# A change to a kernel

A Trainium2 kernel in raw Bass. Each change is traced through the code before it is run; then its result is given, and at the end why.

## The inputs

From the reference program:

~~~python
kernel_name = 'mk_flamingo_gated_d1_seqx_r4_0bcec6'
~~~

The reference program's inputs, by name, type and shape:

~~~text
x: float32 [2, 512, 1024]
ctx_4096: float32 [2, 1024, 1024]
g_xattn: float32 [1]
g_ffn: float32 [1]
L0_xattn_x1_scale: float32 [1]
L0_xattn_x1_zp: float32 [1]
L0_xattn_x2_scale: float32 [1]
L0_xattn_x2_zp: float32 [1]
L0_ffn_W_base: float32 [1024, 1024]
L0_ffn_b_base: float32 [1024]
L0_ffn_W_gate: float32 [8, 1024]
L0_ffn_W_thr: float32 [1024]
L0_ffn_b_thr: float32 [1]
L0_ffn_A_w: float32 [8, 16, 1024]
L0_ffn_B_w: float32 [8, 1024, 16]
~~~

## The kernel

This version passes the check below. Parts that the changes do not touch are left out, as marked.

~~~python
from contextlib import ExitStack
import concourse.bass as bass
from concourse import mybir
F32 = mybir.dt.float32
F32R = mybir.dt.float32r
BF16 = mybir.dt.bfloat16
FP16 = mybir.dt.float16
U8 = mybir.dt.uint8
ALU = mybir.AluOpType
ACT = mybir.ActivationFunctionType
AX = mybir.AxisListType
P = 128
CENTRE = 128.0
EPS = 1e-5
SCALING = 2.0
MAX_THRESHOLD = 0.125
def gated_block(nc, x, ctx_in, g_x, g_f, x1_scale, x1_zp, x2_scale, x2_zp,
                W_base, b_base, W_gate, W_thr, b_thr, A_w, B_w, out):
    B, S, D = x.shape
    O = W_base.shape[0]
    E, R, _ = A_w.shape
    assert E * R == P and O == D
    KT = D // P
    MT = S // P
    T = B * MT
    H = 512
    NH = D // H
    KH = KT // NH
    CPH = KT // 2
    CPB = NH * CPH
    G = P + E + 1
    GP = G + G % 2
    WC = GP + O
    NP = 3
    step = -(-WC // (2 * NP)) * 2
    piece = [(i * step, min((i + 1) * step, WC)) for i in range(NP)]
    outp = [(max(GP - a, 0), max(a - GP, 0), b - max(a, GP)) for a, b in piece]
    NS = 6
    NW = 2
    NU = 3
    A1_AFTER = 3
    WH = O // P // NH
    OWN_W = 4
    chunks = [("A", 0), ("gates", 0)] + [("W", o) for o in range(OWN_W)] + [("B", 0)]
    chunks += [("ctx", c) for c in range(CPB, B * CPB)]
    slot_of = {key: n % NS for n, key in enumerate(chunks)}
    turn_of = {key: n // NS + 1 for n, key in enumerate(chunks)}
    early = [("A", 0, 0), ("A", 0, 1), ("gates", 0, 0)] + [("W", o, i) for o in range(2) for i in range(NH)]
    late = [("W", o, i) for o in range(2, O // P) for i in range(NH)] + [("B", 0, 0), ("B", 0, 1)]
    flips = [("q1", t) for t in range(MT)] + [("rows", 0), ("cols", 0, 0), ("cols", 0, 1)] + early
    flips += [("ln", 0, 0), ("ln", 0, 1)] + late[:3]
    for t in range(T):
        if t == A1_AFTER:
            flips += [("rows", 1), ("cols", 1, 0), ("cols", 1, 1)]
        if t == 0:
            flips += late[3:12]
        if t + 1 < T:
            flips += [("ln", t + 1, 0), ("ln", t + 1, 1)]
        flips += [("hw", t, 0)]
        if t == 0:
            flips += late[12:]
    flip_no = {key: n for n, key in enumerate(flips)}
    flip_bank_of, before_in_bank, last_in_bank = {}, {}, {}
    n_alternate = 0
    for n, key in enumerate(flips):
        if key in early:
            i = (5, 0, 7, 6, 5, 0, 6)[early.index(key)]
        elif key in late:
            i = (5, 3, 7, 4, 5, 3, 4, 5, 3, 4, 5, 3, 4, 5)[late.index(key)]
        else:
            i = 6 + n_alternate % 2
            n_alternate += 1
        flip_bank_of[key] = i
        before_in_bank[key] = last_in_bank.get(i)
        last_in_bank[i] = key
    copies = [k for k in flips if k[0] == "q1"]
    col_sums = [k for k in flips if k[0] == "cols"]
    reads = [k for k in flips if k[0] not in ("q1", "cols")]
    split_keys = [k for k in reads if k[0] != "rows"]
    copy_no = {key: n for n, key in enumerate(copies)}
    read_no = {key: n for n, key in enumerate(reads)}
    split_no = {key: n for n, key in enumerate(split_keys)}
    col_adds = [(0, 0, 1), (0, 1, 1), (0, 0, 2), (0, 0, 3), (0, 1, 2), (0, 1, 3)]
    col_adds += [(1, 1, 0), (1, 1, 1), (1, 1, 2), (1, 0, 0), (1, 1, 3), (1, 0, 1), (1, 0, 2), (1, 0, 3)]
    own_col_adds = [(0, 0, 0), (0, 1, 0)]
    es = ExitStack()
    with es:
        def sb(name, shape, dt=F32):
            return es.enter_context(nc.sbuf_tensor(name, shape, dt))
        def sem(name):
            return es.enter_context(nc.semaphore(name))
# ... lines 92 to 110 left out
        mhalf = sb("mhalf", [P, 1])
        prm = sb("prm", [P, 8])
        con = sb("con", [P, 16])
        st = sb("st", [P, T, 2, 6])
# ... lines 115 to 118 left out
        with nc.sbuf_tensor("landing", [P, KT * WC + 2 * O + 4 * D], F32) as landing:
# ... lines 120 to 125 left out
        after_WTl = KT * WC
        own_home = {("ctx", c): landing[:, c * WC + GP:c * WC + GP + 2 * H] for c in range(CPB)}
        own_home["W", OWN_W] = landing[:, after_WTl:after_WTl + D]
        own_home["W", OWN_W + 1] = landing[:, after_WTl + O:after_WTl + O + D]
        own_home["W", OWN_W + 2] = landing[:, after_WTl + 2 * O + D:after_WTl + 2 * O + 2 * D]
        own_home["W", OWN_W + 3] = landing[:, after_WTl + 2 * O + 3 * D:after_WTl + 2 * O + 4 * D]
        def home(key):
            return own_home[key] if key in own_home else ring[:, slot_of[key], :]
        bank = [es.enter_context(nc.psum_tensor(f"bank{i}", [P, H], F32)) for i in range(8)]
        S1, Z1, S2, Z2, GX, GF, BT_ = [prm[:, i:i + 1] for i in range(7)]
        prow = rt[0:1, :]
        ones_row = gt[0:1, :, :].rearrange("p a b -> p (a b)")
# ... lines 138 to 144 left out
        scales_spread = sem("scales_spread")
        scales_copied = sem("scales_copied")
        params_spread = sem("params_spread")
        s_prm = sem("s_prm")
# ... lines 149 to 151 left out
        s_ident = sem("s_ident")
# ... lines 153 to 164 left out
        flipped = sem("flipped")
        flip_hi = sem("flip_hi")
        col_added = sem("col_added")
        flip_read = sem("flip_read")
        q1T_copied = sem("q1T_copied")
        q1_transposed = [sem(f"q1_transposed{m}") for m in range(MT)]
# ... lines 171 to 202 left out
        def _(sp):
            def load_x(t):
                b, m = t // MT, t % MT
                sp.dma_start(xs[:, t, :], x[b, m * P:(m + 1) * P, :]).then_inc(x_loaded[t], 16)
            def load_own(key):
                dst, src = source(key)
                sp.dma_start(dst, src).then_inc(own_loaded[key], 16)
            def load(n):
                key = chunks[n]
                if n >= NS:
# ... lines 213 to 217 left out
                    else:
                        last = (old[0], old[1], 0 if old[0] == "gates" else 1)
                        sp.wait_ge(flipped, flip_no[last] + 1)
                s = slot_of[key]
                if key[0] == "gates":
# ... lines 223 to 227 left out
            def transpose_q1(t):
                m = t % MT
                sp.wait_ge(q1_ready, t + 1)
                if m == 0:
                    sp.wait_ge(prod_ready, NH * MT)
                sp.dma_start(q1T[:, :, m * P:(m + 1) * P], q1[:, t % 2, :], transpose=True).then_inc(q1_transposed[m], 16)
            for t in range(MT):
                load_x(t)
# ... lines 236 to 265 left out
        def arrived(eng, key):
            if key in own_home:
                eng.wait_ge(own_loaded[key], 16)
                return
            eng.wait_ge(slot_loaded[slot_of[key]], 16 * turn_of[key])
# ... lines 271 to 288 left out
        def prod_bank(h, m):
            return ((3, 4, 5, 0), (1, 2, 3, 4))[h][m]
        @block.gpsimd
        def _(pool):
            n_step = [0]
            def link(ins):
                n_step[0] += 1
                ins.then_inc(pool_step, 1)
                pool.wait_ge(pool_step, n_step[0])
            nc.gpsimd.memset(ones_row[:, :], 1.0).then_inc(ones_ready, 1)
            link(nc.gpsimd.memset(idf[:, :], 0.0))
            link(nc.gpsimd.affine_select(out=idf[:, :], in_=idf[:, :], compare_op=ALU.not_equal, fill=1.0,
                                         base=0, pattern=[[-1, P]], channel_multiplier=1))
            nc.gpsimd.tensor_copy(idb[:, :], idf[:, :]).then_inc(s_ident, 1)
            nc.gpsimd.memset(ones_b[:, :], 1.0).then_inc(s_ident, 1)
            nc.gpsimd.memset(ones_h[:, :], 1.0).then_inc(s_ident, 1)
            link(nc.gpsimd.memset(mhalf[:, :], -0.5))
            if GP > G:
                nc.gpsimd.memset(WTh[:, :, G:GP].bitcast(F32), 0.0).then_inc(s_ident, 1)
                nc.gpsimd.memset(WTl[:, :, G:GP].bitcast(F32), 0.0).then_inc(s_ident, 1)
            def ln_coefs(i, t):
                pool.wait_ge(moments[i], 2 * (t + 1))
                ve, y, c, scale, bias = [cf[:, i, t, n:n + 1] for n in range(5)]
                if i == 0:
                    link(nc.gpsimd.tensor_tensor(y, ve, mhalf[:, :], ALU.pow))
                    if t == 0:
                        pool.wait_ge(s_recip, 1)
                    link(nc.gpsimd.tensor_tensor(scale, y, R1, ALU.mult))
                    nc.gpsimd.tensor_scalar(bias, c, scale, Z1, ALU.mult, ALU.add).then_inc(coefs[i], 1)
                else:
                    link(nc.gpsimd.tensor_tensor(scale, ve, mhalf[:, :], ALU.pow))
                    nc.gpsimd.tensor_tensor(bias, c, scale, ALU.mult).then_inc(coefs[i], 1)
            n_add = [0]
            def sum_k(c):
                b, h, k2 = c // CPB, c % CPB // CPH, c % CPH
                pool.wait_ge(q2_ready, c + 1)
                tiles = [q2[:, 2 * k2 + i, h * H:(h + 1) * H] for i in range(2)]
                if k2 == 0:
                    nc.gpsimd.tensor_tensor(colacc[:, h, :], tiles[0], tiles[1], ALU.add).then_inc(col_added, 1)
                    n_add[0] += 1
                else:
                    for tile in tiles:
                        pool.wait_ge(col_added, n_add[0])
                        nc.gpsimd.tensor_tensor(colacc[:, h, :], colacc[:, h, :], tile, ALU.add).then_inc(col_added, 1)
                        n_add[0] += 1
            def add_columns(batch):
                pool.wait_ge(q1_affine, (batch + 1) * MT)
                for b, h, m in [c for c in col_adds if c[0] == batch]:
                    pool.wait_ge(cols_scaled, col_sums.index(("cols", b, h)) + 1)
                    if h == 0:
                        pool.wait_ge(x1_part, b * NH * MT + m + 1)
                    part = xs[:, b * MT + m, h * H:(h + 1) * H]
                    nc.gpsimd.tensor_tensor(part, part, colbc[:, h * H:(h + 1) * H], ALU.add).then_inc(cols_added, 1)
                    if (b, h, m) in ((0, 0, 2), (1, 1, 3)):
                        ln_coefs(1, b * MT)
            def add_bias(t):
                pool.wait_ge(row_added, t + 1)
                nc.gpsimd.tensor_tensor(xs[:, t, :], xs[:, t, :], tb[:, :], ALU.add).then_inc(xb_ready, 1)
            for m in range(MT):
                ln_coefs(0, m)
            add_columns(0)
            ln_coefs(1, 1)
            ln_coefs(1, 2)
            ln_coefs(0, MT)
            ln_coefs(0, MT + 1)
            pool.wait_ge(bias_scaled, 1)
            for t in range(T):
                if t == A1_AFTER:
                    add_columns(1)
                    for m in range(MT + 1, T):
                        ln_coefs(1, m)
                add_bias(t)
                if t == 0:
                    ln_coefs(1, 3)
                    ln_coefs(0, MT + 2)
                if t + 2 == A1_AFTER:
                    ln_coefs(0, MT + 3)
                    for c in range(CPB, CPB + 2):
                        sum_k(c)
                if t + 1 == A1_AFTER:
                    for c in range(CPB + 2, 2 * CPB):
                        sum_k(c)
        @block.scalar
        def _(act):
            for i, p in enumerate((x1_scale, x1_zp, x2_scale, x2_zp)):
                act.dma_start(prow[:, i:i + 1], p.rearrange("(a d) -> a d", a=1)).then_inc(s_scales, 16)
            for i, p in enumerate((g_x, g_f, b_thr)):
                act.dma_start(prow[:, 4 + i:5 + i], p.rearrange("(a d) -> a d", a=1)).then_inc(s_param, 16)
            def affine_q1(t):
                if t >= 2:
                    act.wait_ge(q1_ready, t - 1)
                act.wait_ge(coefs[0], t + 1)
                nc.scalar.activation(q1u[:, t % 2, :], xs[:, t, :], ACT.Identity, bias=cf[:, 0, t, 4:5],
                                     scale=cf[:, 0, t, 3:4]).then_inc(q1_affine, 1)
            def affine_ctx(c):
                arrived(act, ("ctx", c))
                s = home(("ctx", c))
                if c >= NU:
                    act.wait_ge(q2_ready, c - NU + 1)
                nc.scalar.activation(q2u[:, c % NU, :], s, ACT.Identity, bias=Z2, scale=R2).then_inc(ctx_affine, 1)
            def add_row_term(t):
                if t % MT == 0:
                    act.wait_ge(flip_read, read_no["rows", t // MT] + 1)
                act.wait_ge(ln_ready, t + 1)
                nc.scalar.activation(xs[:, t, :], xs[:, t, :], ACT.Identity, bias=rt[:, t:t + 1],
                                     scale=1.0).then_inc(row_added, 1)
            def scale_columns(b, h):
                act.wait_ge(flipped, flip_no["cols", b, h] + 1)
                act.wait_ge(s_const, 1)
                nc.scalar.activation(colbc[:, h * H:(h + 1) * H], bank[flip_bank_of["cols", b, h]][:, :],
                                     ACT.Identity, scale=D1C).then_inc(cols_scaled, 1)
            def split_hi(key):
                act.wait_ge(flipped, flip_no[key] + 1)
                if key[0] == "ln" and key[1] >= 2:
                    act.wait_ge(base_part, NP * (key[1] - 1))
                if key[0] == "hw" and key[1]:
                    act.wait_ge(base_part, NP * key[1])
                src, hi, _ = split_views(key)
                nc.scalar.copy(hi, src).then_inc(flip_hi, 1)
            def normalise(t):
                if t >= NW:
                    act.wait_ge(flipped, flip_no["ln", t - NW, 1] + 1)
                w = work[:, t % NW, :]
                act.wait_ge(coefs[1], t + 1)
                nc.scalar.activation(w, xs[:, t, :], ACT.Identity, bias=cf[:, 1, t, 4:5],
                                     scale=cf[:, 1, t, 3:4]).then_inc(ln_ready, 1)
            def gate_exps(t):
                j = t % 2
                g = bank[3 * j]
                act.wait_ge(g_ready, t + 1)
                act.wait_ge(max_ready, t + 1)
                nc.scalar.activation(gt[:, j, 2:3], g[:, G - 1:G], ACT.Exp, bias=NBT, scale=-1.0).then_inc(exp_ready, 1)
                nc.scalar.activation(gt[:, j, 8:8 + E], g[:, P:P + E], ACT.Exp, bias=gt[:, j, 1:2],
                                     accum_out=gt[:, j, 4:5]).then_inc(exp_ready, 1)
            act.wait_ge(scales_spread, 1)
            nc.scalar.copy(prm[:, 0:4], bank[1][:, 256:260]).then_inc(scales_copied, 1)
            affine_q1(0)
            affine_q1(1)
            act.wait_ge(s_recip, 2)
            affine_ctx(0)
            affine_q1(2)
            affine_ctx(1)
            affine_q1(3)
            affine_ctx(2)
            act.wait_ge(params_spread, 1)
            nc.scalar.copy(prm[:, 4:7], bank[2][:, 0:3]).then_inc(s_prm, 1)
            act.wait_ge(s_prm, 1)
            nc.scalar.activation(TGX, GX, ACT.Tanh).then_inc(s_tanh, 1)
            nc.scalar.activation(TGF, GF, ACT.Tanh).then_inc(s_tanh, 1)
            for c in range(3, CPB):
                affine_ctx(c)
            scale_columns(0, 0)
            scale_columns(0, 1)
            for key in early:
                split_hi(key)
            normalise(0)
            for key in [("ln", 0, 0), ("ln", 0, 1)] + late[:7]:
                split_hi(key)
            normalise(1)
            for key in late[7:10]:
                split_hi(key)
            act.wait_ge(s_bias, 16)
            nc.scalar.activation(tb[:, :], tb[:, :], ACT.Identity, scale=TGF).then_inc(bias_scaled, 1)
            for t in range(T):
                if t + 1 == MT:
                    normalise(MT)
                if t == 0:
                    arrived(act, ("B", 0))
                    act.wait_ge(cols_added, NH * MT - len(own_col_adds))
                    act.wait_ge(x1_part, NH * MT)
                    nc.scalar.activation(colbc[:, :].rearrange("p (j e r) -> p e j r", j=8, e=E),
                                         ring[:, slot_of["B", 0], :].rearrange("p (e j r) -> p e j r", e=E, j=8),
                                         ACT.Identity, scale=SCALING).then_inc(b_regrouped, 1)
                gate_exps(t)
                add_row_term(t)
                if t == 0:
                    for key in late[10:12]:
                        split_hi(key)
                if t + 1 < T:
                    split_hi(("ln", t + 1, 0))
                    split_hi(("ln", t + 1, 1))
                split_hi(("hw", t, 0))
                if t == 0:
                    for key in late[12:]:
                        split_hi(key)
                if t + 2 < T and t + 2 != MT:
                    normalise(t + 2)
                if t + 3 == A1_AFTER:
                    affine_q1(MT)
                    affine_q1(MT + 1)
                    affine_ctx(CPB)
                    affine_ctx(CPB + 1)
                    affine_ctx(CPB + 2)
                if t + 2 == A1_AFTER:
                    affine_q1(MT + 2)
                    affine_q1(MT + 3)
                    affine_ctx(CPB + 3)
                    affine_ctx(CPB + 4)
                if t + 1 == A1_AFTER:
                    affine_ctx(CPB + 5)
                    affine_ctx(CPB + 6)
                    affine_ctx(CPB + 7)
                    scale_columns(1, 0)
                    scale_columns(1, 1)
        @block.vector
        def _(dve):
            n_step = [0]
            def link(ins):
                n_step[0] += 1
                ins.then_inc(dve_step, 1)
                dve.wait_ge(dve_step, n_step[0])
            def step(ins):
                n_step[0] += 1
                ins.then_inc(dve_step, 1)
            def copy_q1T(t):
                m = t % MT
                dve.wait_ge(flipped, flip_no["q1", t] + 1)
                nc.vector.tensor_copy(q1T[:, :, m * P:(m + 1) * P],
                                      bank[flip_bank_of["q1", t]][:, :].bitcast(BF16).rearrange("p (k c) -> p k c", k=KT)
                                      ).then_inc(q1T_copied, 1)
            def half_stats(i, t, h):
                b, m = t // MT, t % MT
                if i == 0:
                    dve.wait_ge(x_loaded[t], 16)
                else:
                    dve.wait_ge(x1_part, (b * NH + h) * MT + m + 1)
                    if (b, h, m) not in own_col_adds:
                        dve.wait_ge(cols_added, col_adds.index((b, h, m)) + 1)
                nc.vector.bn_stats(st[:, t, h, :], xs[:, t, h * H:(h + 1) * H]).then_inc(dve_step, 1)
                n_step[0] += 1
            def ln_moments(i, t, halves=range(NH)):
                for h in halves:
                    half_stats(i, t, h)
                ln_inputs(i, t)
            def ln_inputs(i, t):
                dve.wait_ge(dve_step, n_step[0])
                mean, var = mv[:, i, t, 0:1], mv[:, i, t, 1:2]
                link(nc.vector.bn_aggr(mv[:, i, t, :], st[:, t, :, :].rearrange("p a b -> p (a b)")))
                nc.vector.tensor_scalar(cf[:, i, t, 0:1], var, EPS, None, ALU.add).then_inc(moments[i], 1)
                nc.vector.tensor_scalar(cf[:, i, t, 2:3], mean, -1.0, None, ALU.mult).then_inc(moments[i], 1)
            def round_q1(t):
                dve.wait_ge(q1_affine, t + 1)
                if t >= MT + 2:
                    dve.wait_ge(q1_transposed[t - 2 - MT], 16)
                elif t >= 2:
                    dve.wait_ge(flipped, flip_no["q1", t - 2] + 1)
                nc.vector.tensor_scalar(q1[:, t % 2, :], q1u[:, t % 2, :], -CENTRE, None, ALU.add).then_inc(q1_ready, 1)
            def round_ctx(c):
                b, h, k2 = c // CPB, c % CPB // CPH, c % CPH
                dve.wait_ge(ctx_affine, c + 1)
                q = q2[:, 2 * k2:2 * k2 + 2, h * H:(h + 1) * H]
                if b:
                    dve.wait_ge(prod_ready, NH * MT)
                nc.vector.tensor_scalar(q, q2u[:, c % NU, :].rearrange("p (k n) -> p k n", k=2),
                                        -CENTRE, None, ALU.add).then_inc(q2_ready, 1)
            def row_term(b):
                dve.wait_ge(flipped, flip_no["rows", b] + 1)
                nc.vector.tensor_scalar(rt[:, b * MT:(b + 1) * MT], bank[flip_bank_of["rows", b]][:, 0:MT], RROW, BROW,
                                        ALU.mult, ALU.add).then_inc(flip_read, 1)
            def add_product(b, h, m):
                n = (b * NH + h) * MT + m
                dve.wait_ge(prod_ready, n + 1)
                if h and (b, h, m) not in own_col_adds:
                    dve.wait_ge(cols_added, col_adds.index((b, h, m)) + 1)
                part = xs[:, b * MT + m, h * H:(h + 1) * H]
                nc.vector.scalar_tensor_tensor(out=part, in0=bank[prod_bank(h, m)][:, :], scalar=CA, in1=part,
                                               op0=ALU.mult, op1=ALU.add).then_inc(x1_part, 1)
            def add_column(b, h, m):
                dve.wait_ge(cols_scaled, col_sums.index(("cols", b, h)) + 1)
                if h == 0:
                    dve.wait_ge(x1_part, b * NH * MT + m + 1)
                part = xs[:, b * MT + m, h * H:(h + 1) * H]
                link(nc.vector.tensor_tensor(part, part, colbc[:, h * H:(h + 1) * H], ALU.add))
            def split_lo(key):
                dve.wait_ge(flip_hi, split_no[key] + 1)
                src, hi, lo = split_views(key)
                nc.vector.tensor_tensor(lo, src, hi.bitcast(F32), ALU.subtract).then_inc(flip_read, 1)
            def gate_max(t):
                j = t % 2
                dve.wait_ge(g_ready, t + 1)
                nc.vector.tensor_reduce(gt[:, j, 1:2], bank[3 * j][:, P:P + E], AX.X, ALU.max,
                                        negate=True).then_inc(max_ready, 1)
            def gate_weights(t):
                j = t % 2
# ... lines 573 to 582 left out
                link(nc.vector.tensor_scalar(g[:, 33:34], g[:, 32:33], 0.0, g[:, 32:33], ALU.is_equal, ALU.add))
                link(nc.vector.reciprocal(g[:, 34:35], g[:, 33:34]))
                if t:
                    dve.wait_ge(flipped, flip_no["hw", t - 1, 0] + 1)
                nc.vector.scalar_tensor_tensor(out=hw[:, :].rearrange("p (e r) -> p e r", e=E),
                                               in0=bank[3 * j][:, 0:P].rearrange("p (e r) -> p e r", e=E),
                                               scalar=g[:, 34:35],
                                               in1=g[:, 24:24 + E].unsqueeze(2).to_broadcast([P, E, R]),
                                               op0=ALU.mult, op1=ALU.mult).then_inc(hw_ready, 1)
            def finish(t):
                j = t % 2
                dve.wait_ge(xb_ready, t + 1)
                for i, (a, c, n) in enumerate(outp):
                    dve.wait_ge(base_part, NP * t + i + 1)
                    part = xs[:, t, c:c + n]
                    nc.vector.scalar_tensor_tensor(out=part, in0=bank[3 * j + i][:, a:a + n], scalar=TGF, in1=part,
                                                   op0=ALU.mult, op1=ALU.add).then_inc(out_part, 1)
            ln_moments(0, 0)
            ln_moments(0, 1)
            dve.wait_ge(scales_copied, 1)
            nc.vector.reciprocal(R1, S1).then_inc(s_recip, 1)
            nc.vector.reciprocal(R2, S2).then_inc(s_recip, 1)
            ln_moments(0, 2)
            round_q1(0)
            ln_moments(0, 3)
            round_q1(1)
            copy_q1T(0)
            round_ctx(0)
            copy_q1T(1)
            round_q1(2)
            round_ctx(1)
            copy_q1T(2)
            round_q1(3)
            round_ctx(2)
            copy_q1T(3)
            link(nc.vector.tensor_scalar(D1, Z1, -1.0, CENTRE, ALU.mult, ALU.add))
            link(nc.vector.tensor_scalar(D2, Z2, -1.0, CENTRE, ALU.mult, ALU.add))
            link(nc.vector.tensor_tensor(SS, S1, S2, ALU.mult))
            dve.wait_ge(s_tanh, 2)
            link(nc.vector.tensor_tensor(CA, SS, TGX, ALU.mult))
            nc.vector.tensor_tensor(D1C, CA, D1, ALU.mult).then_inc(s_const, 1)
            dve.wait_ge(s_const, 1)
            link(nc.vector.tensor_tensor(RROW, CA, D2, ALU.mult))
            link(nc.vector.tensor_tensor(Z1D, RROW, D1, ALU.mult))
            link(nc.vector.tensor_scalar(BROW, Z1D, float(D), None, ALU.mult))
            round_ctx(3)
            row_term(0)
            for c in range(4, CPB):
                round_ctx(c)
            link(nc.vector.tensor_scalar(NBT, BT_, -1.0, None, ALU.mult))
            for m in range(MT):
                add_product(0, 0, m)
            add_column(0, 0, 0)
            half_stats(1, 0, 0)
            add_column(0, 1, 0)
            add_product(0, 1, 0)
            split_lo(early[0])
            ln_moments(1, 0, (1,))
            split_lo(early[1])
            split_lo(early[2])
# ... lines 643 to 650 left out
            for key in late[:3]:
                split_lo(key)
            ln_moments(1, 1)
            for key in late[3:10]:
                split_lo(key)
            for t in range(T):
# ... lines 657 to 660 left out
                        split_lo(key)
                if t + 1 < T:
                    split_lo(("ln", t + 1, 0))
                    split_lo(("ln", t + 1, 1))
                split_lo(("hw", t, 0))
                if t == 0:
                    ln_moments(1, 2)
                    for key in late[12:]:
                        split_lo(key)
                    ln_moments(0, MT)
                    ln_moments(0, MT + 1)
                    ln_moments(1, 3)
                if t == A1_AFTER:
                    for m in range(1, MT):
                        ln_moments(1, MT + m)
                if t == 0:
                    ln_moments(0, MT + 2)
                if t + 2 == A1_AFTER:
                    ln_moments(0, MT + 3)
                    round_q1(MT)
                    round_q1(MT + 1)
                    round_ctx(CPB)
                    round_ctx(CPB + 1)
                    round_ctx(CPB + 2)
                if t + 1 == A1_AFTER:
                    round_q1(MT + 3)
                    round_ctx(CPB + 3)
                    round_ctx(CPB + 4)
                    round_ctx(CPB + 5)
                finish(t)
                if t + 2 == A1_AFTER:
                    round_q1(MT + 2)
                if t + 1 == A1_AFTER:
                    round_ctx(CPB + 6)
                    row_term(1)
                    round_ctx(CPB + 7)
                    add_product(1, 0, 0)
                    add_product(1, 0, 1)
                    add_product(1, 0, 2)
                    add_product(1, 0, 3)
                    add_product(1, 1, 0)
                    add_product(1, 1, 1)
                    add_product(1, 1, 2)
                    ln_moments(1, MT)
                    add_product(1, 1, 3)
        @block.tensor
        def _(pe):
            mm = nc.tensor.matmul
            def flip_bank(key):
                old = before_in_bank[key]
                if old and old in copy_no:
                    pe.wait_ge(q1T_copied, copy_no[old] + 1)
                elif old in col_sums:
                    pe.wait_ge(cols_scaled, col_sums.index(old) + 1)
                elif old:
                    pe.wait_ge(flip_read, read_no[old] + 1)
                return bank[flip_bank_of[key]]
            def flip_q1(t):
                pe.wait_ge(q1_ready, t + 1)
                pb = flip_bank(("q1", t))[:, :].bitcast(BF16)
                for k in range(KT):
                    ins = nc.tensor.transpose(pb[:, k * P:(k + 1) * P], q1[:, t % 2, k * P:(k + 1) * P], idb[:, :])
                ins.then_inc(flipped, 1)
            def row_sums(b):
                if b == 0:
                    pe.wait_ge(q1T_copied, MT)
                else:
                    for done in q1_transposed:
                        pe.wait_ge(done, 16)
                pb = flip_bank(("rows", b))
                for m in range(MT):
                    for k in range(KT):
                        ins = mm(pb[:, m:m + 1], q1T[:, k, m * P:(m + 1) * P], ones_b[:, 0:1],
                                 start=(k == 0), stop=(k == KT - 1))
                ins.then_inc(flipped, 1)
            def product_step(h, m, k):
                return mm(bank[prod_bank(h, m)][:, :], q1T[:, k, m * P:(m + 1) * P],
                          q2[:, k, h * H:(h + 1) * H], start=(k == 0), stop=(k == KT - 1))
            def product_chunk(k2, tiles):
                pe.wait_ge(q2_ready, k2 + 1)
                for m in tiles:
                    pe.wait_ge(q1T_copied, m + 1)
                    for k in (2 * k2, 2 * k2 + 1):
                        ins = product_step(0, m, k)
                    if k == KT - 1:
                        ins.then_inc(prod_ready, 1)
            def first_half(after_chunk):
                b = 1
                for k2 in range(CPH):
                    pe.wait_ge(q2_ready, b * NH * CPH + k2 + 1)
                    for m in range(MT):
                        if k2 == 0:
                            pe.wait_ge(q1_transposed[m], 16)
                        if k2 == 0 and m == 3:
                            pe.wait_ge(out_part, NP * (A1_AFTER - 1) + 1)
                        for k in (2 * k2, 2 * k2 + 1):
                            ins = product_step(0, m, k)
                        if k == KT - 1:
                            ins.then_inc(prod_ready, 1)
                    if k2 in after_chunk:
                        after_chunk[k2]()
            def second_half(b, after_tile):
                for k2 in range(CPH):
                    pe.wait_ge(q2_ready, (b * NH + 1) * CPH + k2 + 1)
                    if b == 0:
                        column_step(1, k2)
                    for m in range(2):
                        for k in (2 * k2, 2 * k2 + 1):
                            ins = product_step(1, m, k)
                        if k == KT - 1:
                            ins.then_inc(prod_ready, 1)
                    if k2 == 2 and 0 in after_tile:
                        after_tile[0]()
                for m in range(1, MT):
                    if m >= 2:
                        pe.wait_ge(x1_part, b * NH * MT + m - 1)
                        for k in range(KT):
                            ins = product_step(1, m, k)
                        ins.then_inc(prod_ready, 1)
                    if m in after_tile:
                        after_tile[m]()
            def column_step(h, k2):
                pb = flip_bank(("cols", 0, h)) if k2 == 0 else bank[flip_bank_of["cols", 0, h]]
                pe.wait_ge(q2_ready, h * CPH + k2 + 1)
                for k in (2 * k2, 2 * k2 + 1):
                    ins = mm(pb[:, :], ones_b[:, :], q2[:, k, h * H:(h + 1) * H], start=(k == 0), stop=(k == KT - 1))
                if k2 == CPH - 1:
                    ins.then_inc(flipped, 1)
            def column_sums(h):
                pb = flip_bank(("cols", 1, h))
                pe.wait_ge(col_added, (h + 1) * (KT - 1))
                mm(pb[:, :], ones_h[:, :], colacc[:, h, :], start=True, stop=True).then_inc(flipped, 1)
            def flip_weight(key):
                if key[0] == "gates":
                    flip_gates()
                elif key[0] == "B":
                    flip_B(key[2])
                else:
                    flip_weights(*key)
            def flip_weights(kind, n, i):
                pb = flip_bank((kind, n, i))
                s = home((kind, n))
                if i == 0:
                    arrived(pe, (kind, n))
                for k in range(KH):
                    ins = nc.tensor.transpose(pb[:, k * P:(k + 1) * P], s[:, (i * KH + k) * P:(i * KH + k + 1) * P],
                                              idf[:, :])
                ins.then_inc(flipped, 1)
            def flip_gates():
                arrived(pe, ("gates", 0))
                pe.wait_ge(gates_loaded, 16)
                pb = flip_bank(("gates", 0, 0))
                for k in range(KT):
                    ins = nc.tensor.transpose(pb[:, k * 16:k * 16 + E + 1],
                                              ring[0:E + 1, slot_of["gates", 0], k * P:(k + 1) * P],
                                              idf[0:E + 1, 0:E + 1])
                ins.then_inc(flipped, 1)
            def flip_B(i):
                pb = flip_bank(("B", 0, i))
                pe.wait_ge(b_regrouped, 1)
                for j in range(4):
                    ins = nc.tensor.transpose(pb[:, j * P:(j + 1) * P], colbc[:, (4 * i + j) * P:(4 * i + j + 1) * P],
                                              idf[:, :])
                ins.then_inc(flipped, 1)
            def flip_ln(t):
                pe.wait_ge(ln_ready, t + 1)
                s = work[:, t % NW, :]
                for i in range(NH):
                    pb = flip_bank(("ln", t, i))
                    for k in range(KH):
                        ins = nc.tensor.transpose(pb[:, k * P:(k + 1) * P],
                                                  s[:, (i * KH + k) * P:(i * KH + k + 1) * P], idf[:, :])
                    ins.then_inc(flipped, 1)
            def combined(t, i, weights=(), middle=None):
                j = t % 2
                a, b = piece[i]
                o = bank[3 * j + i][:, 0:b - a]
                weights = list(weights)
                for k in range(KT):
                    hi, lo = lnTh[:, j, k * P:(k + 1) * P], lnTl[:, j, k * P:(k + 1) * P]
                    mm(o, hi, WTh[:, k, a:b], start=(k == 0), stop=False, skip_group_check=True)
                    mm(o, hi, WTl[:, k, a:b], start=False, stop=False, skip_group_check=True)
                    ins = mm(o, lo, WTh[:, k, a:b], start=False, stop=(k == KT - 1), skip_group_check=True)
                    if weights and k == 1:
                        pe.wait_ge(x1_part, NH * MT)
# ... lines 846 to 849 left out
                if i == 0:
                    ins.then_inc(g_ready, 1)
            def flip_hw(t):
                pe.wait_ge(hw_ready, t + 1)
                pb = flip_bank(("hw", t, 0))
                nc.tensor.transpose(pb[:, 0:P], hw[:, :], idf[:, :]).then_inc(flipped, 1)
            def moe(t, pieces):
                j = t % 2
                pe.wait_ge(flip_read, read_no[late[-1] if t == 0 else ("hw", t, 0)] + 1)
                hi, lo = hwTh[:, :], hwTl[:, :]
                for i in pieces:
                    a, c, n = outp[i]
                    o = bank[3 * j + i][:, a:a + n]
                    mm(o, hi, BTh[:, c:c + n], start=False, stop=False, skip_group_check=True)
                    mm(o, hi, BTl[:, c:c + n], start=False, stop=False, skip_group_check=True)
                    mm(o, lo, BTh[:, c:c + n], start=False, stop=True, skip_group_check=True).then_inc(base_part, 1)
            def keep_busy(n):
                for _ in range(n):
                    mm(bank[1][:, 0:P], idb[:, :], idb[:, :], start=True, stop=True)
            def flip_early(a, b):
                pe.wait_ge(x1_part, MT)
                for key in early[a:b]:
                    flip_weight(key)
            pe.wait_ge(ones_ready, 1)
            pe.wait_ge(s_scales, 4 * 16)
            mm(bank[1][:, 256:260], ones_row[:, :], prow[:, 0:4], start=True, stop=True).then_inc(scales_spread, 1)
            pe.wait_ge(s_param, 3 * 16)
            mm(bank[2][:, 0:3], ones_row[:, :], prow[:, 4:7], start=True, stop=True).then_inc(params_spread, 1)
            pe.wait_ge(s_ident, 3 + 2 * (GP > G))
            pe.wait_ge(coefs[0], 1)
            keep_busy(32)
            flip_q1(0)
            keep_busy(6)
            flip_q1(1)
            keep_busy(6)
            product_chunk(0, (0, 1))
            flip_q1(2)
            product_chunk(1, (0, 1))
            flip_q1(3)
            product_chunk(0, (2, 3))
            row_sums(0)
            product_chunk(1, (2, 3))
            for k2 in range(CPH):
                column_step(0, k2)
                if k2 >= 2:
                    product_chunk(k2, range(MT))
            second_half(0, {1: lambda: flip_early(0, 4),
                            2: lambda: flip_early(4, 7)})
            flip_ln(0)
            flip_weight(late[0])
            pe.wait_ge(x1_part, NH * MT - 1)
            flip_weight(late[1])
            flip_weight(late[2])
            pe.wait_ge(flip_read, read_no[early[5]] + 1)
            for t in range(T):
                if t == A1_AFTER:
                    first_half({0: lambda: (row_sums(1), column_sums(0))})
                    pe.wait_ge(out_part, NP * t)
                    column_sums(1)
                    second_half(1, {})
                    pe.wait_ge(x1_part, 2 * NH * MT - 1)
                if t >= 2:
                    pe.wait_ge(out_part, NP * (t - 1))
                if t == 1:
                    pe.wait_ge(flip_read, read_no[late[-1]] + 1)
                pe.wait_ge(flip_read, read_no["ln", t, 1] + 1)
                combined(t, 0, late[3:10] if t == 0 else ())
                if t == 0:
                    for key in late[10:12]:
# ... lines 919 to 921 left out
                if t == 0:
                    pe.wait_ge(flip_read, read_no[late[5]] + 1)
                if t == A1_AFTER:
                    pe.wait_ge(x1_part, 2 * NH * MT)
                combined(t, 1)
                flip_hw(t)
                if t == 0:
                    pe.wait_ge(flip_read, read_no[late[11]] + 1)
                if t == 0:
                    combined(t, 2, late[12:])
                else:
                    combined(t, 2, middle=lambda: moe(t, (0, 1)))
                moe(t, (0, 1, 2) if t == 0 else (2,))
_INS = ['x', 'ctx_4096', 'g_xattn', 'g_ffn', 'L0_xattn_x1_scale', 'L0_xattn_x1_zp', 'L0_xattn_x2_scale',
        'L0_xattn_x2_zp', 'L0_ffn_W_base', 'L0_ffn_b_base', 'L0_ffn_W_gate', 'L0_ffn_W_thr', 'L0_ffn_b_thr',
        'L0_ffn_A_w', 'L0_ffn_B_w']
def kernel(**inputs):
# ... lines 939 to 944 left out
    for name in _INS:
        a = _np.ascontiguousarray(inputs[name])
        arrays[f"in_{name}_dram"] = a
        args.append(nc.dram_tensor(f"in_{name}_dram", a.shape, _mybir.dt.from_np(a.dtype), kind="ExternalInput").ap())
    shape = inputs['x'].shape
    args.append(nc.dram_tensor("out_0_dram", shape, _mybir.dt.float32, kind="ExternalOutput").ap())
# ... lines 951 to 954 left out
~~~

## The check

Each version is built for the chip and then run in the instruction-level simulator with its race detector on. The run must end, and the outputs must be finite and agree with the reference within bounds. A version can fail by a data race, a semaphore race, a deadlock, NaN or inf, wrong values, a read of memory that it has not written, or a refusal by the build. The simulator fills memory that was never written with NaN and refuses most reads of bytes that still belong to an earlier tile. The race detector takes semaphore waits and drains, with what follows from them, as order. Queue order serves between TensorE's matmuls and transposes, except in the row-tile case below; on another engine it does not order a compute instruction's write after an earlier compute instruction's read, whatever the distance. It also counts as data races, when nothing orders them, two engines on one PSUM bank and 32-partition quadrant, reads included; two matmuls from different row tiles of one tiling mode into one bank and quadrant; and two Pool instructions in which different Q7 cores both read or both write the same 16 partitions, the cores being counted from each operand's start partition. A wait on an engine's compute instruction covers its earlier compute instructions. Most reads of SBUF or PSUM bytes last written under another tensor's name are refused, padding included.

## Change 1, to the kernel above

~~~diff
--- before.py
+++ after.py
@@ -65,6 +65,8 @@
     for n, key in enumerate(flips):
         if key in early:
             i = (5, 0, 7, 6, 5, 0, 6)[early.index(key)]
+        elif key == ("rows", 0):
+            i = 2
         elif key in late:
             i = (5, 3, 7, 4, 5, 3, 4, 5, 3, 4, 5, 3, 4, 5)[late.index(key)]
         else:
@@ -363,10 +365,10 @@
                     ln_coefs(0, MT + 2)
                 if t + 2 == A1_AFTER:
                     ln_coefs(0, MT + 3)
-                    for c in range(CPB, CPB + 2):
+                    for c in range(CPB, CPB + 4):
                         sum_k(c)
                 if t + 1 == A1_AFTER:
-                    for c in range(CPB + 2, 2 * CPB):
+                    for c in range(CPB + 4, 2 * CPB):
                         sum_k(c)
         @block.scalar
         def _(act):
@@ -423,6 +425,8 @@
             act.wait_ge(scales_spread, 1)
             nc.scalar.copy(prm[:, 0:4], bank[1][:, 256:260]).then_inc(scales_copied, 1)
             affine_q1(0)
+            act.wait_ge(params_spread, 1)
+            nc.scalar.copy(prm[:, 4:7], bank[2][:, 0:3]).then_inc(s_prm, 1)
             affine_q1(1)
             act.wait_ge(s_recip, 2)
             affine_ctx(0)
@@ -430,8 +434,6 @@
             affine_ctx(1)
             affine_q1(3)
             affine_ctx(2)
-            act.wait_ge(params_spread, 1)
-            nc.scalar.copy(prm[:, 4:7], bank[2][:, 0:3]).then_inc(s_prm, 1)
             act.wait_ge(s_prm, 1)
             nc.scalar.activation(TGX, GX, ACT.Tanh).then_inc(s_tanh, 1)
             nc.scalar.activation(TGF, GF, ACT.Tanh).then_inc(s_tanh, 1)
@@ -467,6 +469,8 @@
                 if t + 1 < T:
                     split_hi(("ln", t + 1, 0))
                     split_hi(("ln", t + 1, 1))
+                if t + 1 == A1_AFTER:
+                    affine_ctx(CPB + 5)
                 split_hi(("hw", t, 0))
                 if t == 0:
                     for key in late[12:]:
@@ -474,18 +478,17 @@
                 if t + 2 < T and t + 2 != MT:
                     normalise(t + 2)
                 if t + 3 == A1_AFTER:
-                    affine_q1(MT)
-                    affine_q1(MT + 1)
                     affine_ctx(CPB)
                     affine_ctx(CPB + 1)
                     affine_ctx(CPB + 2)
+                    affine_q1(MT)
+                    affine_q1(MT + 1)
                 if t + 2 == A1_AFTER:
                     affine_q1(MT + 2)
                     affine_q1(MT + 3)
                     affine_ctx(CPB + 3)
                     affine_ctx(CPB + 4)
                 if t + 1 == A1_AFTER:
-                    affine_ctx(CPB + 5)
                     affine_ctx(CPB + 6)
                     affine_ctx(CPB + 7)
                     scale_columns(1, 0)
@@ -598,12 +601,14 @@
                     nc.vector.scalar_tensor_tensor(out=part, in0=bank[3 * j + i][:, a:a + n], scalar=TGF, in1=part,
                                                    op0=ALU.mult, op1=ALU.add).then_inc(out_part, 1)
             ln_moments(0, 0)
-            ln_moments(0, 1)
+            half_stats(0, 1, 0)
             dve.wait_ge(scales_copied, 1)
             nc.vector.reciprocal(R1, S1).then_inc(s_recip, 1)
             nc.vector.reciprocal(R2, S2).then_inc(s_recip, 1)
-            ln_moments(0, 2)
+            ln_moments(0, 1, (1,))
+            half_stats(0, 2, 0)
             round_q1(0)
+            ln_moments(0, 2, (1,))
             ln_moments(0, 3)
             round_q1(1)
             copy_q1T(0)
@@ -676,20 +681,20 @@
                 if t == 0:
                     ln_moments(0, MT + 2)
                 if t + 2 == A1_AFTER:
+                    round_ctx(CPB)
+                    round_ctx(CPB + 1)
+                    round_ctx(CPB + 2)
                     ln_moments(0, MT + 3)
                     round_q1(MT)
                     round_q1(MT + 1)
-                    round_ctx(CPB)
-                    round_ctx(CPB + 1)
-                    round_ctx(CPB + 2)
                 if t + 1 == A1_AFTER:
                     round_q1(MT + 3)
-                    round_ctx(CPB + 3)
-                    round_ctx(CPB + 4)
                     round_ctx(CPB + 5)
                 finish(t)
                 if t + 2 == A1_AFTER:
                     round_q1(MT + 2)
+                    round_ctx(CPB + 3)
+                    round_ctx(CPB + 4)
                 if t + 1 == A1_AFTER:
                     round_ctx(CPB + 6)
                     row_term(1)
@@ -721,18 +726,18 @@
                 for k in range(KT):
                     ins = nc.tensor.transpose(pb[:, k * P:(k + 1) * P], q1[:, t % 2, k * P:(k + 1) * P], idb[:, :])
                 ins.then_inc(flipped, 1)
-            def row_sums(b):
-                if b == 0:
-                    pe.wait_ge(q1T_copied, MT)
-                else:
-                    for done in q1_transposed:
-                        pe.wait_ge(done, 16)
+            def row_sums(b, tiles=range(MT)):
                 pb = flip_bank(("rows", b))
-                for m in range(MT):
+                for m in tiles:
+                    if b == 0:
+                        pe.wait_ge(q1T_copied, m + 1)
+                    else:
+                        pe.wait_ge(q1_transposed[m], 16)
                     for k in range(KT):
                         ins = mm(pb[:, m:m + 1], q1T[:, k, m * P:(m + 1) * P], ones_b[:, 0:1],
                                  start=(k == 0), stop=(k == KT - 1))
-                ins.then_inc(flipped, 1)
+                if tiles[-1] == MT - 1:
+                    ins.then_inc(flipped, 1)
             def product_step(h, m, k):
                 return mm(bank[prod_bank(h, m)][:, :], q1T[:, k, m * P:(m + 1) * P],
                           q2[:, k, h * H:(h + 1) * H], start=(k == 0), stop=(k == KT - 1))
@@ -871,13 +876,15 @@
                 for key in early[a:b]:
                     flip_weight(key)
             pe.wait_ge(ones_ready, 1)
+            pe.wait_ge(s_ident, 3 + 2 * (GP > G))
+            keep_busy(20)
             pe.wait_ge(s_scales, 4 * 16)
             mm(bank[1][:, 256:260], ones_row[:, :], prow[:, 0:4], start=True, stop=True).then_inc(scales_spread, 1)
+            keep_busy(12)
             pe.wait_ge(s_param, 3 * 16)
             mm(bank[2][:, 0:3], ones_row[:, :], prow[:, 4:7], start=True, stop=True).then_inc(params_spread, 1)
-            pe.wait_ge(s_ident, 3 + 2 * (GP > G))
             pe.wait_ge(coefs[0], 1)
-            keep_busy(32)
+            keep_busy(16)
             flip_q1(0)
             keep_busy(6)
             flip_q1(1)
@@ -885,14 +892,19 @@
             product_chunk(0, (0, 1))
             flip_q1(2)
             product_chunk(1, (0, 1))
+            row_sums(0, (0, 1))
             flip_q1(3)
-            product_chunk(0, (2, 3))
-            row_sums(0)
-            product_chunk(1, (2, 3))
+            product_chunk(0, (2,))
+            product_chunk(1, (2,))
+            row_sums(0, (2,))
+            product_chunk(0, (3,))
+            product_chunk(1, (3,))
+            row_sums(0, (3,))
             for k2 in range(CPH):
                 column_step(0, k2)
                 if k2 >= 2:
                     product_chunk(k2, range(MT))
+            pe.wait_ge(flip_read, read_no["rows", 0] + 1)
             second_half(0, {1: lambda: flip_early(0, 4),
                             2: lambda: flip_early(4, 7)})
             flip_ln(0)
~~~

### Trace

1. The hunks in order.
 - `flips` loop: `("rows", 0)` goes to bank 2 and no longer advances `n_alternate`, so later keys swap between banks 6 and 7.
 - Pool: `sum_k` is regrouped as 8..11 in t=1 and 12..15 in t=2.
 - ACT prologue: the copy `prm[:, 4:7]` from bank 2 moves between `affine_q1(0)` and `affine_q1(1)`.
 - ACT loop: `affine_ctx(CPB + 5)` moves before `split_hi(("hw", 2, 0))`. In t=0, ctx 8..10 now precede the affine passes of q1 4 and 5.
 - DVE prologue: the statistics of tiles 1 and 2 are split into halves around the reciprocals and `round_q1(0)`.
 - DVE loop: `round_ctx(8..10)` comes earlier in t=1, and `round_ctx(11)`, `round_ctx(12)` follow `finish(1)`.
 - PE `row_sums`: takes a tile list, with per-tile waits and one increment at the end.
 - PE prologue: the `s_ident` wait is earlier, and `keep_busy(20)`, `keep_busy(12)`, `keep_busy(16)` replace `keep_busy(32)`. These touch bank 1.
 - PE product order: `row_sums(0, ...)` is interleaved with the product chunks, and a wait on `flip_read` for rows 0 is added before `second_half(0, ...)`.

2. Bank 2 and `("rows", 0)`. Its earlier content is `mm(bank[2][:, 0:3], ...)`, read by ACT in `nc.scalar.copy(prm[:, 4:7], bank[2][:, 0:3])`. `before_in_bank[("rows", 0)]` is None, so `flip_bank` waits for nothing. Can `row_sums(0, (0, 1))` write bank 2 while ACT still reads it? The first statement for m=0 is `pe.wait_ge(q1T_copied, 1)`, but PE has by then passed `flip_q1(1)`, which waits `q1_ready` >= 2. `round_q1(1)` waits `q1_affine` >= 2, and `affine_q1(1)` stands after the bank 2 copy on ACT. A wait on an engine's compute instruction covers its earlier compute instructions, so the read is ordered.

3. Bank 2 afterwards. `row_term(0)` reads bank 2 on DVE, and `product_step(1, 1, k)` writes it (`prod_bank(1, 1)` = 2). The new `pe.wait_ge(flip_read, read_no["rows", 0] + 1)` puts the write after the read: rows 0 is the first entry of `reads`, so the wait is `flip_read` >= 1, and `row_term(0)` is the first increment. Does it block for ever? `row_term(0)` needs `flipped` >= 5, met by four q1 flips and `row_sums(0, (3,))`. It follows `round_ctx(3)`, which needs only ACT work. PE reaches the wait after chunks 0..3 (`q2_ready` 4). No cycle.

4. `row_sums` in pieces. For the tiles (0, 1), (2,), (3,), only the last has `tiles[-1] == 3` and increments `flipped`. It follows `flip_q1(3)`, so `flipped` goes 4 to 5, matching `flip_no` 4. Each column m is a closed group before the next column's `start=True` clears the bank's bits; the Trainium skill states for PSUM that only bits are cleared, not data. The sums stay right. `row_sums(1)` uses the default range and still increments once.

5. Banks 6 and 7. The alternate order is now q1: 6, 7, 6, 7; cols (0,0): 6; cols (0,1): 7; ln (0,0): 6; ln (0,1): 7. `before_in_bank` is recomputed: cols (0,0) follows q1 2 and waits `q1T_copied` >= 3, early[2] in bank 7 follows cols (0,1) and waits `cols_scaled` >= 2, early[3] in bank 6 follows cols (0,0), and late[2] in bank 7 follows ln (0,1). `column_step` takes bank and wait from the same tables. No stale index.

6. PE prologue, bank 1. The new order is:
 - `keep_busy(20)`
 - `pe.wait_ge(s_scales, 4 * 16)`
 - `mm(bank[1][:, 256:260], ...).then_inc(scales_spread, 1)`
 - `keep_busy(12)`
 - `pe.wait_ge(s_param, 3 * 16)`

 `keep_busy` issues `mm(bank[1][:, 0:P], idb[:, :], idb[:, :], start=True, stop=True)`, a write over all 128 partitions, so all four quadrants of bank 1. Its operand `idb` is ready: the `s_ident` wait (3 + 2 if padding exists) counts every Pool increment of that semaphore, `tensor_copy(idb)` among them.

7. Who else uses bank 1 then? ACT does `act.wait_ge(scales_spread, 1)` and `nc.scalar.copy(prm[:, 0:4], bank[1][:, 256:260]).then_inc(scales_copied, 1)`. `scales_spread` rises at the matmul's completion, so the copy may start exactly as the 12 matmuls run. Is there a wait by PE on that copy before `keep_busy(12)`? `scales_copied` is awaited only by DVE in `dve.wait_ge(scales_copied, 1)`. Between the spread matmul and `keep_busy(12)` no PE wait stands.

8. What ordered this earlier? `keep_busy(32)` stood behind `pe.wait_ge(coefs[0], 1)`. `coefs[0]` comes from Pool's `ln_coefs(0, 0)`, which with t == 0 does `pool.wait_ge(s_recip, 1)`; `s_recip` comes from DVE after `scales_copied`. Of the three calls that replace `keep_busy(32)`, that chain now covers only `keep_busy(16)`. The 12 matmuls precede it on PE and lie outside it.

9. Do disjoint columns (0:128 against 256:260) save it? The Trainium skill's PSUM page says a PE write and a ScalarE read on one bank and quadrant collide even at disjoint columns, and the check counts two engines on one bank and quadrant as a race. Bank 1, all quadrants, PE write against ACT read, unordered: a data race. It does not depend on a left-out line, since both accesses and every wait between them on PE are printed.

10. The remaining places. `keep_busy(20)` precedes the spread matmul on PE, and no other engine touches bank 1 before it. The params matmul in bank 2 has no earlier user. The DVE statistics: `half_stats(0, 1, 0)` and `ln_moments(0, 1, (1,))` fill both halves of `st[:, 1]`, and `ln_inputs` waits `dve_step` at the full count before `bn_aggr`. Tile 2 is alike.

11. The ctx pipeline of the second batch. `affine_ctx(8..10)` waits `q2_ready` >= 6..8, already met. `affine_ctx(11)` and `affine_ctx(12)` need 9 and 10, given in t=1 by `round_ctx(8)` and `round_ctx(9)`. `affine_ctx(13)` needs 11, given in t=1. Pool's `sum_k(11)` in t=1 needs 12, given by `round_ctx(11)` after `finish(1)`; that waits `xb_ready` >= 2 from `add_bias(1)`, which precedes the sums on Pool. No cycle. The load of ctx 13 depends partly on lines of `load` left out.

12. Weighing. The one fault is in the prologue, before any output: PE's `keep_busy(12)` on bank 1 against ACT's copy of the scales from bank 1. Nothing orders them on any schedule, and the copy is released by the very matmul that precedes the 12. The values would probably survive in the simulator, since the columns are disjoint, so the race detector is what should report it. The forecast is a data race as a PSUM bank conflict.

Verdict before the run: it fails with a data race (chance of passing: 4 in 100).

### Result

The version failed with a data race.

~~~text
PsumBankConflict: PSUM bank conflict (core 0): Activation READ(bank1) and the earlier PE WRITE(bank1) both use PSUM bank 1, partitions 0-31, and nothing orders them: the earlier instruction is PE instruction #33 and engine Activation is only synchronized with PE instructions through #21.
Prior Instruction I-1224 :  PE Matmult out=[dt.float32@bank1_set:[[512, 128], [1, 128]]] in=[dt.bfloat16@idb_set:[[128, 128], [1, 128]], dt.bfloat16@idb_set:[[128, 128], [1, 128]]] start_tensor_calc=True stop_tensor_calc=True tile_size=(128, 128) tile_position=(0, 0) 
Current Instruction I-323 : ACT TensorCopy wait:S[scales_spread]>=1 out=[dt.float32@prm_set:[[8, 128], [1, 4]]] in=[dt.float32@bank1_set+256:[[512, 128], [1, 4]]]  update:S[scales_copied]++1
~~~

## Trying a fix

Steps 7 to 9 of the trace found it: the PE WRITE(bank1), I-1224 with `idb` operands, belongs to `keep_busy(12)`, and the Activation READ, I-323, waits only for `scales_spread`. A repair must make PE wait for `scales_copied` before those matmuls.

~~~diff
--- before.py
+++ after.py
@@ -881,4 +881,5 @@
             pe.wait_ge(s_scales, 4 * 16)
             mm(bank[1][:, 256:260], ones_row[:, :], prow[:, 0:4], start=True, stop=True).then_inc(scales_spread, 1)
+            pe.wait_ge(scales_copied, 1)
             keep_busy(12)
             pe.wait_ge(s_param, 3 * 16)
~~~

The wait puts all 12 matmuls, and every later PE write of bank 1, after ACT's read. The copy needs only the spread matmul, which precedes the wait, so no cycle arises; `scales_copied` rises once and may serve PE and DVE together. Bank 2 is ordered through `q1_ready`. The remaining risk is a second fault behind this early one, mainly in the reordered ctx pipeline, whose loads are partly left out. Chance of passing: 88 in 100.

The patched version passed the check.

The pass confirms that PE's wait on ACT's copy closes the conflict; the patched version was not run on a chip. This cures the fault. "A repair must make PE wait for `scales_copied`" is too strong: giving the 12 matmuls a bank other than 1 that is free then would also separate them from the copy. The wait gives up the overlap of those 12 matmuls with the copy and keeps the rest of the change.

## Why change 1 failed

The check's rule decides: two engines on one PSUM bank and quadrant need an order, even at disjoint columns. Before the change `pe.wait_ge(coefs[0], 1)` gave it, through Pool's wait on `s_recip` and DVE's on `scales_copied`.

A chip would be exposed too (not run): the Trainium skill's PSUM page reports `PSUM_COLLISION`, status 1004 and mostly wrong data for the reader when a TensorE write and a ScalarE read overlap.

The trace in hindsight. Steps 7 to 9 decided it, and they hold: step 7 asked whether PE waits for the copy before `keep_busy(12)`, step 8 named the lost protection, and step 9 applied the bank-and-quadrant rule. The pass of the patched version also settles, for the simulator, the doubts closed in steps 2 to 5 and 10 to 11, since those hunks stay in it. The load of ctx 13 in step 11 rested in part on left-out lines, as the step said.

To carry over. When warm-up matmuls are moved ahead of a wait, follow that wait's chain to see which reads and writes of their PSUM bank by another engine it covered: each such access to the same bank and quadrant needs an order against the matmuls, by that wait or another, even at disjoint columns.
